# A change to a kernel

A Trainium2 kernel in Tile for eight cores. Each change is traced through the code before it is run; then its result is given, and at the end why.

## The inputs

From the reference program:

~~~python
kernel_name = 'mk_sandwich_d1_jaxref_r8_d1d55c'
~~~

The reference program's inputs, by name, type and shape, before any split over the cores:

~~~text
L0_attn_x: bfloat16 [4, 1024, 128]
L0_attn_W_dq: bfloat16 [128, 32]
L0_attn_W_uq: bfloat16 [32, 128]
L0_attn_W_dkv: bfloat16 [128, 32]
L0_attn_W_uk: bfloat16 [32, 128]
L0_attn_W_uv: bfloat16 [32, 128]
L0_attn_W_o: bfloat16 [128, 128]
L0_ffn_wqkv: bfloat16 [2, 128, 1536]
L0_ffn_q_scale: bfloat16 [2, 64]
L0_ffn_k_scale: bfloat16 [2, 64]
L0_ffn_wo: bfloat16 [2, 512, 128]
L0_ffn_ln_g: bfloat16 [2, 128]
L0_ffn_ln_b: bfloat16 [2, 128]
L0_ffn_w1: bfloat16 [2, 128, 682]
L0_ffn_b1: bfloat16 [2, 682]
L0_ffn_w2: bfloat16 [2, 341, 128]
L0_ffn_b2: bfloat16 [2, 128]
~~~

## The kernel

This version passes the check below.

~~~python
import ml_dtypes
import numpy as np
import concourse.bass as bass
from concourse import mybir
BF = mybir.dt.bfloat16
F32 = mybir.dt.float32
ACT = mybir.ActivationFunctionType
ALU = mybir.AluOpType
S = 1024
T = 580
BASE1 = 448
NEG = -1e30
CHUNKS = [(0, 256), (256, 324)]
def input_shard_spec():
    return {
        "L0_attn_x": (("core_a", "core_b"), None, None),
        "L0_attn_W_uq": (None, "hbm"),
        "L0_attn_W_uk": (None, "hbm"),
        "L0_attn_W_uv": (None, "hbm"),
    }
def _tables():
    D = 64
    half_idx = np.arange(0, D, 2, dtype=np.float64)
    inv = 1.0 / 10000.0 ** (half_idx / D)
    base = (half_idx + 0.4 * D) / (1.4 * D)
    out = np.zeros((2, 4, 128, T), np.float64)
    for h in range(2):
        t = np.arange(T) + h * BASE1
        f = inv[:, None] * t[None, :]
        power = (t - 512) / 32.0
        sc = base[:, None] ** power[None, :]
        c, s = np.cos(f), np.sin(f)
        cq = np.concatenate([c * sc, c * sc], 0)
        sq = np.concatenate([-s * sc, s * sc], 0)
        ck = np.concatenate([c / sc, c / sc], 0)
        sk = np.concatenate([-s / sc, s / sc], 0)
        for i, a in enumerate((cq, sq, ck, sk)):
            out[h, i] = np.concatenate([a, a], 0)
    return out.astype(ml_dtypes.bfloat16)
def _consts():
    ident = np.eye(128)
    r = np.arange(64)[:, None]
    q = np.arange(64)[None, :]
    cur = np.where(q >= r, 0.0, NEG)
    prev = np.where(r >= q, 0.0, NEG)
    none = np.full((64, 64), NEG)
    ev, od, ev0 = np.concatenate([cur, prev]), np.concatenate([prev, cur]), np.concatenate([cur, none])
    rep = lambda m: np.tile(m[:, None, :], (1, 4, 1)).reshape(128, 256)
    mask = np.concatenate([rep(ev), rep(od)], 1)
    mask0 = np.concatenate([rep(ev0), rep(od)], 1)
    k = np.arange(128)[:, None]
    tri = np.where(k <= np.arange(128)[None, :], 0.0, NEG)
    selg = np.zeros((128, 256))
    selg[:64, 14] = 1
    selg[64:, 15] = 1
    etop = np.zeros((128, 128))
    etop[:64, :64] = np.eye(64)
    ebot = ident - etop
    onesp = np.zeros((128, 4, 32))
    for a in range(4):
        onesp[:, a, 8 * a:8 * a + 8] = 1
    c = np.concatenate([ident, tri, onesp.reshape(128, 128), np.zeros((128, 128)), etop, ebot, np.ones((128, 128)), mask, mask0, selg], 1)
    selb = np.zeros((128, 8, 128))
    for t in range(8):
        selb[2 * t, t, :64] = 1
        selb[2 * t + 1, t, 64:] = 1
    return c.astype(ml_dtypes.bfloat16), selb.reshape(128, 1024).astype(ml_dtypes.bfloat16)
def kernel(tc, ins, outs):
    nc = tc.nc
    out = outs[0]
    g = {k.replace("L0_attn_", "a_").replace("L0_ffn_", "f_"): v for k, v in ins.items()}
    PE, DVE, AC, PL, SP = nc.tensor, nc.vector, nc.scalar, nc.gpsimd, nc.sync
    mm = PE.matmul
    pid = nc.partition_id()
    half = pid % 2
    tab_np = _tables()
    cst_np, selb_np = _consts()
    tab_d = nc.inline_tensor(tab_np, name="ropetab")
    cst_d = nc.inline_tensor(cst_np, name="cst")
    selb_d = nc.inline_tensor(selb_np, name="selbt")
    x = g["a_x"]
    BLK = [(b * 128, min(128, T - b * 128)) for b in range(5)]
    import contextlib
    st = contextlib.ExitStack()
    with st:
        cp = st.enter_context(tc.sbuf_pool(name="const", bufs=1))
        wk = st.enter_context(tc.sbuf_pool(name="work", bufs=3))
        sm = st.enter_context(tc.sbuf_pool(name="small", bufs=4))
        def ct(shape, name, dt=BF):
            return cp.tile(shape, dt, name=name)
        xall = ct([128, 8, 128], "xall")
        SP.dma_start(out=xall[:, 0:4, :], in_=x[0, 0:512, :].rearrange("(b p) c -> p b c", p=128))
        wd = ct([128, 64], "wd")
        AC.dma_start(out=wd[:, 0:32], in_=g["a_W_dq"][:, :])
        AC.dma_start(out=wd[:, 32:64], in_=g["a_W_dkv"][:, :])
        cst = ct([128, cst_np.shape[1]], "cst")
        SP.dma_start(out=cst[:, 0:512], in_=cst_d[:, 0:512])
        wu = ct([64, 64], "wu")
        AC.dma_start(out=wu[0:32, :], in_=g["a_W_uq"][:, :])
        AC.dma_start(out=wu[32:64, :], in_=g["a_W_uk"][:, :])
        wuv = ct([64, 64], "wuv")
        AC.dma_start(out=wuv[32:64, :], in_=g["a_W_uv"][:, :])
        SP.dma_start(out=xall[:, 4:8, :], in_=x[0, 512:1024, :].rearrange("(b p) c -> p b c", p=128))
        cs_ = lambda i: cst[:, 128 * i:128 * i + 128]
        ident, tri, zer, etop, ebot, ones = cs_(0), cs_(1), cs_(3), cs_(4), cs_(5), cs_(6)
        onesp = cs_(2).rearrange("p (t c) -> p t c", c=32)
        maskA, mask0, selg = cst[:, 896:1408], cst[:, 1408:1920], cst[:, 1920:2176]
        eps = ct([128, 1], "eps", F32)
        DVE.memset(eps[:], 1e-5)
        zf = ct([128, 512], "zf")
        DVE.memset(zf[:], 0)
        wup = ct([64, 2, 128], "wup")
        DVE.memset(wup[:], 0)
        VP = ct([128, 8, 8, 32], "VP")
        PL.memset(VP[:, 0:4], 0)
        PL.memset(VP[:, 4:8], 0)
        for p0 in (0, 32):
            w_ = wu[p0:p0 + 32, :].rearrange("p (a j d) -> p a j d", a=2, d=8)
            A_ = wup[p0:p0 + 32, 0, :].rearrange("p (j s) -> p j s", s=32)
            B_ = wup[p0:p0 + 32, 1, :].rearrange("p (j s) -> p j s", s=32)
            DVE.tensor_copy(out=A_[:, :, 0:8], in_=w_[:, 0, :, :])
            DVE.tensor_copy(out=B_[:, 2:4, 0:8], in_=w_[:, 1, 0:2, :])
            DVE.tensor_copy(out=B_[:, 0:2, 0:8], in_=w_[:, 1, 2:4, :])
        def rstd_of(mv, n, m=128):
            r = sm.tile([128, 8], F32, name="rstd")
            AC.activation(out=r[0:m, 0:n], in_=mv[0:m, 0:n, 1], func=ACT.Ln, bias=eps[0:m, :])
            AC.activation(out=r[0:m, 0:n], in_=r[0:m, 0:n], func=ACT.Exp, scale=-0.5)
            return r
        def stats(src, mv, i, m):
            bs = sm.tile([128, 6], F32, name="bnst")
            DVE.bn_stats(out=bs[0:m, :], in_=src)
            DVE.bn_aggr(out=mv[0:m, i, :], in_=bs[0:m, :])
        def lnorm_block(src, m, dst, mv, r, i):
            DVE.tensor_scalar(out=dst, in0=src, scalar1=mv[0:m, i, 0:1], scalar2=r[0:m, i:i + 1], op0=ALU.subtract, op1=ALU.mult)
        AC.preload_act_table_set("natural_log_exp_and_others")
        SL = 1028
        QT = ct([128, 2, S], "QT")
        KT = ct([128, 2, S], "KT")
        every = ct([64, 8, SL], "every")
        OT = ct([64, SL], "OT")
        xnT = ct([128, S], "xnT")
        cT = ct([64, S], "cT")
        DVE.memset(OT[:, S:SL], 0)
        def load_rest():
            L = {}
            L["xown"] = xown = ct([128, 5, 128], "xown")
            SP.dma_start(out=xown[:, 0:4, :], in_=x[0, bass.ds(half * BASE1, 512), :].rearrange("(b p) c -> p b c", p=128))
            SP.dma_start(out=xown[0:64, 4, :], in_=x[0, bass.ds(half * BASE1 + 512, 64), :])
            SP.dma_start(out=xown[64:68, 4, :], in_=x[0, 576:580, :])
            L["woa"] = woa = ct([64, 2, 128], "woa")
            SP.dma_start(out=woa[:], in_=g["a_W_o"][:, :].rearrange("(r p) c -> p r c", p=64))
            SP.dma_start(out=cst[:, 512:2176], in_=cst_d[:, 512:2176])
            L["selb"] = ct([128, 1024], "selb")
            SP.dma_start(out=L["selb"][:], in_=selb_d[:, :])
            qk4 = ct([4, 64], "qk4")
            SP.dma_start(out=qk4[0:2, :], in_=g["f_q_scale"][:, :])
            SP.dma_start(out=qk4[2:4, :], in_=g["f_k_scale"][:, :])
            vec6 = ct([6, 128], "vec6")
            SP.dma_start(out=vec6[0:2, :], in_=g["f_ln_g"][:, :])
            SP.dma_start(out=vec6[2:4, :], in_=g["f_ln_b"][:, :])
            SP.dma_start(out=vec6[4:6, :], in_=g["f_b2"][:, :])
            b1r = ct([2, 682], "b1r")
            SP.dma_start(out=b1r[:], in_=g["f_b1"][:, :])
            tabs = ct([128, 4, T], "tabs")
            SP.dma_start(out=tabs[:], in_=tab_d[bass.ds(half, 1), :, :, :].rearrange("o k p t -> p (o k) t"))
            for nm, shp in (("wq", [128, 1536]), ("wsw", [128, 16, 2, 32]), ("wo", [128, 4, 128]), ("w1", [128, 682]), ("w2", [114, 3, 128])):
                L[nm] = [ct(shp, f"{nm}{l}") for l in range(2)]
            for l in range(2):
                SP.dma_start(out=L["wq"][l][:], in_=g["f_wqkv"][l, :, :])
                wv_ = L["wq"][l][:, 0:1024].rearrange("p (h two d) -> p h two d", two=2, d=32)
                PL.tensor_copy(out=L["wsw"][l][:, :, 0, :], in_=wv_[:, :, 1, :])
                PL.tensor_copy(out=L["wsw"][l][:, :, 1, :], in_=wv_[:, :, 0, :])
                SP.dma_start(out=L["wo"][l][:], in_=g["f_wo"][l, :, :].rearrange("(c p) n -> p c n", p=128))
                SP.dma_start(out=L["w1"][l][:], in_=g["f_w1"][l, :, :])
                SP.dma_start(out=L["w2"][l][0:114, 0:2, :], in_=g["f_w2"][l, 0:228, :].rearrange("(c p) n -> p c n", p=114))
                SP.dma_start(out=L["w2"][l][0:113, 2, :], in_=g["f_w2"][l, 228:341, :])
                SP.dma_start(out=L["w2"][l][113:114, 2, :], in_=g["f_b2"][l:l + 1, :])
            svd = ct([4, 2, 2, 64], "svd")
            for r in range(2):
                DVE.tensor_copy(out=svd[:, 0, r, :], in_=qk4[:])
                DVE.tensor_copy(out=svd[:, 1, r, 0:32], in_=qk4[:, 32:64])
                DVE.tensor_copy(out=svd[:, 1, r, 32:64], in_=qk4[:, 0:32])
            vp = spt([128, 64])
            mm(vp[:, 0:4], lhsT=svd[:, 0, :, :].rearrange("p r d -> p (r d)"), rhs=ident[0:4, 0:4], start=True, stop=True)
            mm(vp[:, 4:8], lhsT=svd[:, 1, :, :].rearrange("p r d -> p (r d)"), rhs=ident[0:4, 0:4], start=True, stop=True)
            mm(vp[:, 8:14], lhsT=vec6[:], rhs=ident[0:6, 0:6], start=True, stop=True)
            i = 14
            for h2 in range(2):
                for (o_, n_) in HC:
                    mm(vp[0:n_, i:i + 2], lhsT=b1r[:, 341 * h2 + o_:341 * h2 + o_ + n_], rhs=ident[0:2, 0:2], start=True, stop=True)
                    i += 2
            vt_ = ct([128, 32], "vecT", F32)
            DVE.tensor_copy(out=vt_[:, 0:14], in_=vp[:, 0:14])
            DVE.tensor_copy(out=vt_[0:113, 14:26], in_=vp[0:113, 14:26])
            DVE.tensor_copy(out=vt_[96:114, 14:18], in_=vp[96:114, 14:18])
            DVE.tensor_copy(out=vt_[96:114, 20:24], in_=vp[96:114, 20:24])
            L["col"] = lambda i: vt_[:, i:i + 1]
            L["tabl"] = [ct([128, 4, T], "tabl0"), tabs]
            for l in range(2):
                for i, c_ in enumerate((l, 4 + l, 2 + l, 6 + l)):
                    DVE.tensor_scalar(out=L["tabl"][l][:, i, :], in0=tabs[:, i, :], scalar1=vt_[:, c_:c_ + 1], scalar2=None, op0=ALU.mult)
            return L
        HC = [(0, 114), (114, 114), (228, 113)]
        cc_ctx = []
        with tc.psum_pool(name="ps1", bufs=1) as ps1:
            def spt(shape=[128, 2, 512], dt=F32):
                return ps1.tile(shape, dt, name="sp", bufs=3)
            def prologue(hb):
                mv = sm.tile([128, 4, 2], F32, name="mv1")
                for b in range(4):
                    stats(xall[:, 4 * hb + b, :], mv, b, 128)
                r = rstd_of(mv, 4)
                yield
                tp = spt([128, 512], BF)
                for b in range(4):
                    xn = wk.tile([128, 128], BF, name="xn")
                    lnorm_block(xall[:, 4 * hb + b, :], 128, xn[:], mv, r, b)
                    PE.transpose(tp[:, 128 * b:128 * b + 128], xn[:], ident)
                cs = slice(512 * hb, 512 * hb + 512)
                DVE.tensor_copy(out=xnT[:, cs], in_=tp[:])
                yield
                cps = spt([64, 512])
                mm(cps[:], lhsT=wd[:], rhs=xnT[:, cs], start=True, stop=True)
                DVE.tensor_copy(out=cT[:, cs], in_=cps[:])
                yield
                if hb == 0:
                    for ab in range(2):
                        for p0, dst in ((0, QT), (32, KT)):
                            pp = spt([128, 512])
                            mm(pp[:], lhsT=wup[p0:p0 + 32, ab, :], rhs=cT[p0:p0 + 32, cs], start=True, stop=True)
                            e = DVE.tensor_copy if p0 == 0 else AC.copy
                            e(out=dst[:, ab, cs], in_=pp[:])
                else:
                    for p0, dst in ((0, QT), (32, KT)):
                        pp = spt()
                        for ab in range(2):
                            mm(pp[:, ab, :], lhsT=wup[p0:p0 + 32, ab, :], rhs=cT[p0:p0 + 32, cs], start=True, stop=True)
                        DVE.tensor_copy(out=dst[:, :, cs], in_=pp[:])
                        yield
                vp_ = spt([128, 4, 64])
                for b in range(4):
                    mm(vp_[:, b, :], lhsT=cT[32:64, 512 * hb + 128 * b:512 * hb + 128 * b + 128], rhs=wuv[32:64, :], start=True, stop=True)
                for a in range(2):
                    for j in range(4):
                        DVE.tensor_copy(out=VP[:, 4 * hb:4 * hb + 4, 4 * a + j, 8 * j:8 * j + 8], in_=vp_[:, :, 32 * a + 8 * j:32 * a + 8 * j + 8])
                yield
            def attn1(qc, side):
                od = ps1.tile([128, 512], F32, name="od", bufs=2)
                nkb = 4 * (qc + 1)
                step = 0
                for kb in range(nkb):
                    q0 = max(0, 128 * kb - 512 * qc)
                    n = 512 - q0
                    diag = kb >= 4 * qc
                    for j in range(4):
                        sp = spt()
                        for ab, rt in ((0, j), (1, (j + 2) % 4)):
                            rr = slice(32 * rt, 32 * rt + 32)
                            mm(sp[:, ab, 0:n], lhsT=KT[rr, ab, 128 * kb:128 * kb + 128], rhs=QT[rr, ab, 512 * qc + q0:512 * qc + 512], start=True, stop=not diag, tile_position=(32 * rt, 0))
                        if diag:
                            for ab in range(2):
                                mm(sp[:, ab, 0:128], lhsT=ident, rhs=tri, start=False, stop=True)
                        pt = wk.tile([128, 2, 512], BF, name="pt", bufs=4)
                        AC.activation(out=pt[:, :, 0:n], in_=sp[:, :, 0:n], func=ACT.Exp, scale=float(1.0 / np.sqrt(8.0)))
                        fl = dict(start=(kb == 0 and j == 0), stop=(kb == nkb - 1 and j == 3))
                        mm(od[0:32, q0:512], lhsT=VP[:, kb, j, :], rhs=pt[:, 0, 0:n], tile_position=(0, 0), **fl)
                        mm(od[32:64, q0:512], lhsT=VP[:, kb, 4 + j, :], rhs=pt[:, 1, 0:n], tile_position=(0, 32), **fl)
                        mm(od[64:96, q0:512], lhsT=onesp[:, j, :], rhs=pt[:, 0, 0:n], tile_position=(0, 64), **fl)
                        mm(od[96:128, q0:512], lhsT=onesp[:, j, :], rhs=pt[:, 1, 0:n], tile_position=(0, 96), **fl)
                        if not fl["stop"]:
                            mm(od[:, 384:512], lhsT=zf[:, 0:128], rhs=zf[:, 0:128], start=False, stop=False, skip_group_check=True)
                        step += 1
                        if side is not None and step % 2 == 0:
                            next(side, None)
                ld = wk.tile([64, 512], F32, name="ld", bufs=2)
                AC.activation(out=ld[:], in_=od[64:128, :], func=ACT.Ln)
                AC.activation(out=ld[:], in_=ld[:], func=ACT.Exp, scale=-1.0)
                DVE.tensor_tensor(out=OT[:, 512 * qc:512 * qc + 512], in0=od[0:64, :], in1=ld[:], op=ALU.mult)
            for i in range(36):
                if i % 12 == 0:
                    wf = ps1.tile([128, 512], F32, name="od", bufs=2)
                mm(wf[:], lhsT=zf[:, 0:128], rhs=zf[:], start=True, stop=True)
            for _ in prologue(0):
                pass
            attn1(0, prologue(1))
            L = load_rest()
            attn1(1, None)
        with tc.collective(replica_groups=[list(range(8))], shared_outs=[every[:]], sems=2) as cc:
            i0 = cc.remote_dma_broadcast_einops(every[:, :, 0:512], OT[:, 0:512], remote_sem=cc.sems[0], repeat="R p f -> S p R f")
            i1 = cc.remote_dma_broadcast_einops(every[:, :, 512:SL], OT[:, 512:SL], remote_sem=cc.sems[1], repeat="R p f -> S p R f")
            cc.wait_inc(cc.sems[0], i0, acquire=[every[:, :, 0:512]])
            cc.wait_inc(cc.sems[1], i1, acquire=[every[:, :, 512:SL]])
        xown, woa, selb, b2r, col = L["xown"], L["woa"], L["selb"], None, L["col"]
        wq, wsw, wo, w1, w2, tabl = (L[k] for k in ("wq", "wsw", "wo", "w1", "w2", "tabl"))
        lng = lambda l: col(8 + l)
        lnb = lambda l: col(10 + l)
        b2c = lambda l: col(12 + l)
        b1 = lambda l, i, n: col(14 + 2 * i + l)[0:n, :]
        ps = st.enter_context(tc.psum_pool(name="ps2", bufs=1))
        def pst(shape, dt=F32, name="mm", bufs=5):
            return ps.tile(shape, dt, name=name, bufs=bufs)
        XS = [ct([128, 64 + T + 2], f"XS{l}") for l in range(2)]
        kT = [ct([128, 4, 64 + T], f"kT{l}") for l in range(2)]
        qT = [ct([128, 4, T], f"qT{l}") for l in range(2)]
        VO = [ct([128, 5, 512], f"VO{l}") for l in range(2)]
        VE = [ct([128, 6, 512], f"VE{l}") for l in range(2)]
        OTn = [ct([128, 4, 1 + T], f"OTn{l}") for l in range(2)]
        hT2 = [ct([128, T], f"hT2{l}") for l in range(2)]
        uT = [ct([114, 3, T], f"uT{l}") for l in range(2)]
        z1 = ct([128, 5, 128], "z1", F32)
        for l in range(2):
            PL.memset(XS[l][:, 0:65], 0)
            PL.memset(XS[l][:, 64 + T:66 + T], 0)
            PL.memset(kT[l][:, :, 0:64], 0)
            PL.memset(OTn[l][:, :, 0:1], 0)
            PL.memset(VE[l][64:128, 0, :], 0)
            PL.memset(uT[l][96:114, 2, :], 1.0)
        pp_ = PE.partition_id()
        ebase = (pp_ // 2) * (2 * SL) + (pp_ % 2) * BASE1
        evf = every[:].rearrange("p r f -> p (r f)")
        x1 = ct([128, 5, 128], "x1", F32)
        def cblks(c):
            u0, n = CHUNKS[c]
            return [(b, ub, m) for b, (ub, m) in enumerate(BLK) if u0 <= ub < u0 + n]
        xa = pst([128, 512], name="ss", bufs=1)
        xb = pst([128, 2, 512], name="sp", bufs=1)
        ys = [xa[:, 0:128], xa[:, 128:256], xb[:, 0, 0:128], xb[:, 0, 128:256], xb[:, 1, 0:128]]
        mvas = [sm.tile([128, 3, 2], F32, name="mvc") for _ in range(2)]
        mvbs = [sm.tile([128, 3, 2], F32, name="mvd") for _ in range(2)]
        for mv in mvas + mvbs:
            DVE.memset(mv[:], 1.0)
        for b, (ub, m) in enumerate(BLK):
            for r in range(2):
                mm(ys[b][0:m, :], lhsT=evf[:, bass.ds(ebase + r * SL + ub, m)], rhs=woa[:, r, :], start=(r == 0), stop=(r == 1))
        def stage_x(c):
            u0, n = CHUNKS[c]
            blks = cblks(c)
            k = len(blks)
            mva, mvb = mvas[c], mvbs[c]
            for i, (b, ub, m) in enumerate(blks):
                stats(ys[b][0:m, :], mva, i, m)
            ra = rstd_of(mva, k)
            yield
            for i, (b, ub, m) in enumerate(blks):
                DVE.scalar_tensor_tensor(out=z1[0:m, b, :], in0=ys[b][0:m, :], scalar=ra[0:m, i:i + 1], in1=xown[0:m, b, :], op0=ALU.mult, op1=ALU.add)
                stats(z1[0:m, b, :], mvb, i, m)
            rb = rstd_of(mvb, k)
            yield
            tp = pst([128, 512], BF)
            for i, (b, ub, m) in enumerate(blks):
                hn = wk.tile([128, 128], BF, name="hn")
                lnorm_block(z1[0:m, b, :], m, hn[0:m, :], mvb, rb, i)
                PE.transpose(tp[:, 128 * i:128 * i + m], hn[0:m, :], ident[0:m, 0:m])
            e = DVE.tensor_copy if c == 0 else AC.copy
            e(out=XS[0][0:64, 64 + u0:64 + u0 + n], in_=tp[0:64, 0:n])
            e(out=XS[0][64:128, 65 + u0:65 + u0 + n], in_=tp[64:128, 0:n])
            mr = sm.tile([128, 3], F32, name="mr", bufs=2)
            PL.tensor_tensor(out=mr[:, 0:k], in0=mva[:, 0:k, 0], in1=ra[:, 0:k], op=ALU.mult)
            for i, (b, ub, m) in enumerate(blks):
                PL.tensor_scalar(out=x1[0:m, b, :], in0=z1[0:m, b, :], scalar1=mr[0:m, i:i + 1], scalar2=None, op0=ALU.subtract)
            yield
        s0, s1 = stage_x(0), stage_x(1)
        for _ in range(3):
            next(s0)
            next(s1)
        for i in range(60):
            if i % 20 == 0:
                wf = pst([128, 512])
            mm(wf[:, 0:128], lhsT=zf[:, 0:128], rhs=zf[:, 0:128], start=True, stop=True)
        res = ct([128, 5, 128], "res")
        PL.memset(res[:, 4, :], 0)
        def stage_a(l, c):
            u0, n = CHUNKS[c]
            X = XS[l]
            hx = X[:, 64 + u0:64 + u0 + n]
            ss = pst([128, 512], name="ss", bufs=1)
            sums = []
            for t in range(8):
                A = pst([128, 512])
                mm(A[:, 0:n], lhsT=wq[l][:, 128 * t:128 * t + 128], rhs=hx, start=True, stop=True)
                B = pst([128, 512])
                mm(B[:, 0:n], lhsT=wsw[l][:, 2 * t:2 * t + 2, :, :].rearrange("p a b c -> p (a b c)"), rhs=hx, start=True, stop=True)
                sq = wk.tile([128, 324], BF, name="sq")
                ab_ = wk.tile([128, 324], BF, name="ab")
                AC.copy(out=ab_[:, 0:n], in_=A[:, 0:n])
                AC.activation(out=sq[:, 0:n], in_=A[:, 0:n], func=ACT.Square)
                mm(ss[:, 0:n], lhsT=selg[:, 14 - 2 * t:142 - 2 * t], rhs=sq[:, 0:n], start=(t == 0), stop=(t == 7))
                i = 0 if t < 4 else 2
                a_ = wk.tile([128, 324], BF, name="ra")
                b_ = wk.tile([128, 324], BF, name="rb")
                DVE.tensor_tensor(out=a_[:, 0:n], in0=ab_[:, 0:n], in1=tabl[l][:, i, u0:u0 + n], op=ALU.mult)
                DVE.tensor_tensor(out=b_[:, 0:n], in0=B[:, 0:n], in1=tabl[l][:, i + 1, u0:u0 + n], op=ALU.mult)
                s_ = wk.tile([128, 324], BF, name="rs", bufs=12)
                PL.tensor_tensor(out=s_[:, 0:n], in0=a_[:, 0:n], in1=b_[:, 0:n], op=ALU.add)
                sums.append(s_)
            rc = wk.tile([128, 324], F32, name="rc")
            DVE.tensor_scalar_max(rc[:, 0:n], ss[:, 0:n], 1e-24)
            rl = wk.tile([128, 324], F32, name="rl")
            AC.activation(out=rl[:, 0:n], in_=rc[:, 0:n], func=ACT.Ln)
            rn = wk.tile([128, 324], BF, name="rn")
            AC.activation(out=rn[:, 0:n], in_=rl[:, 0:n], func=ACT.Exp, scale=-0.5)
            for t in (4, 0, 5, 1, 6, 2, 7, 3):
                R = pst([128, 512])
                mm(R[:, 0:n], lhsT=selb[:, 128 * t:128 * t + 128], rhs=rn[:, 0:n], start=True, stop=True)
                dst = qT[l][:, t, u0:u0 + n] if t < 4 else kT[l][:, t - 4, 64 + u0:64 + u0 + n]
                DVE.tensor_tensor(out=dst, in0=R[:, 0:n], in1=sums[t][:, 0:n], op=ALU.mult)
        def stage_v(l, c):
            X = XS[l]
            for b, ub, m in cblks(c):
                vps = pst([128, 512])
                mm(vps[0:m, :], lhsT=X[:, 64 + ub:64 + ub + m], rhs=wq[l][:, 1024:1536], start=True, stop=True)
                AC.copy(out=VO[l][0:m, b, :], in_=vps[0:m, :])
                PL.tensor_copy(out=VE[l][0:64, b, :], in_=VO[l][0:64, b, :])
                if m == 128:
                    PL.tensor_copy(out=VE[l][64:128, b + 1, :], in_=VO[l][64:128, b, :])
        def stage_b(l, c):
            groups = []
            for b, ub, m in cblks(c):
                ws = [(2 * b, 64, 128)]
                nq = min(64, T - 64 * (2 * b + 1))
                ws.append((2 * b + 1, nq, 64 + nq))
                groups.append((b, ws))
            pend = None
            def fin(b, ws, pt):
                ncol = sum(4 * nq for _, nq, _ in ws)
                ot = pst([128, 512])
                dn = pst([128, 512])
                for par in range(2):
                    c0 = 0
                    for wi, (w, nq, nk) in enumerate(ws):
                        mm(dn[64 * par:64 * par + 64, c0:c0 + 4 * nq], lhsT=ones[0:nk, 0:64], rhs=pt[0:nk, par, c0:c0 + 4 * nq], start=True, stop=True)
                        c0 += 4 * nq
                for par in range(2):
                    c0 = 0
                    for wi, (w, nq, nk) in enumerate(ws):
                        V_ = VE[l] if wi == 0 else VO[l]
                        for hp in range(4):
                            h = 2 * hp + par
                            mm(ot[64 * par:64 * par + 64, c0:c0 + nq], lhsT=V_[0:nk, b, 64 * h:64 * h + 64], rhs=pt[0:nk, par, c0:c0 + nq], start=True, stop=True)
                            c0 += nq
                ld = wk.tile([128, 512], F32, name="lld")
                AC.activation(out=ld[:, 0:ncol], in_=dn[:, 0:ncol], func=ACT.Ln)
                AC.activation(out=ld[:, 0:ncol], in_=ld[:, 0:ncol], func=ACT.Exp, scale=-1.0)
                c0 = 0
                for wi, (w, nq, nk) in enumerate(ws):
                    DVE.tensor_tensor(out=OTn[l][:, :, 1 + 64 * w:1 + 64 * w + nq], in0=ot[:, c0:c0 + 4 * nq].rearrange("p (h q) -> p h q", q=nq), in1=ld[:, c0:c0 + 4 * nq].rearrange("p (h q) -> p h q", q=nq), op=ALU.mult)
                    c0 += 4 * nq
            for b, ws in groups:
                ncol = sum(4 * nq for _, nq, _ in ws)
                sp = pst([128, 2, 512], name="sp", bufs=1)
                mk = mask0 if b == 0 else maskA
                for par in range(2):
                    c0 = 0
                    for wi, (w, nq, nk) in enumerate(ws):
                        mrhs = mk[:, 256 * wi:256 * wi + 256].rearrange("p (h q) -> p h q", q=64)[:, :, 0:nq]
                        mm(sp[:, par, c0:c0 + 4 * nq].rearrange("p (h q) -> p h q", q=nq), lhsT=ident, rhs=mrhs, start=(wi == 0), stop=False, skip_group_check=True)
                        c0 += 4 * nq
                for wi, (w, nq, nk) in enumerate(ws):
                    for hp in range(4):
                        c0 = 256 * wi + hp * nq
                        for par in range(2):
                            pr = slice(64 * par, 64 * par + 64)
                            last = wi == len(ws) - 1 and hp == 3
                            qx = qT[l][pr, hp, 64 * w:64 * w + nq]
                            if wi == 1:
                                mm(sp[0:nk, par, c0:c0 + nq], lhsT=kT[l][pr, hp, 64 * w:64 * w + nk], rhs=qx, start=False, stop=last, skip_group_check=True)
                            else:
                                for hf in range(2):
                                    kk = 64 * (w + 1 - hf)
                                    mm(sp[64 * hf:64 * hf + 64, par, c0:c0 + nq], lhsT=kT[l][pr, hp, kk:kk + 64], rhs=qx, start=False, stop=last, skip_group_check=True, tile_position=(64 * par, 64 * hf))
                pt = wk.tile([128, 2, 512], BF, name="lpt")
                AC.activation(out=pt[:, :, 0:ncol], in_=sp[:, :, 0:ncol], func=ACT.Exp, scale=8.0)
                if pend:
                    fin(*pend)
                pend = (b, ws, pt)
            fin(*pend)
        def ln_chunk(srcs, mvname="mvc"):
            mv = sm.tile([128, 3, 2], F32, name=mvname)
            DVE.memset(mv[:], 1.0)
            for i, (s_, m) in enumerate(srcs):
                stats(s_, mv, i, m)
            return mv, rstd_of(mv, len(srcs))
        def stage_c(l, c):
            X = XS[l]
            u0, n = CHUNKS[c]
            blks = cblks(c)
            Hs = [pst([128, 128]) for _ in blks]
            for i, (b, ub, m) in enumerate(blks):
                for hf in range(2):
                    cs = slice(64 * hf, 64 * hf + 64)
                    for hp in range(4):
                        mm(Hs[i][0:m, cs], lhsT=OTn[l][:, hp, 1 + ub - hf:1 + ub - hf + m], rhs=wo[l][:, hp, cs], start=(hp == 0), stop=False)
                    mm(Hs[i][0:m, cs], lhsT=X[:, 64 + ub:64 + ub + m], rhs=ident[:, cs], start=False, stop=True)
            mv, r = ln_chunk([(Hs[i][0:m, :], m) for i, (b, ub, m) in enumerate(blks)])
            tp = pst([128, 512], BF)
            for i, (b, ub, m) in enumerate(blks):
                hn = wk.tile([128, 128], BF, name="hn")
                lnorm_block(Hs[i][0:m, :], m, hn[0:m, :], mv, r, i)
                PE.transpose(tp[:, 128 * i:128 * i + m], hn[0:m, :], ident[0:m, 0:m])
            DVE.tensor_scalar(out=hT2[l][:, u0:u0 + n], in0=tp[:, 0:n], scalar1=lng(l), scalar2=lnb(l), op0=ALU.mult, op1=ALU.add)
        def stage_d(l, c):
            u0, n = CHUNKS[c]
            for c_, (o_, n_) in enumerate(HC):
                G = pst([128, 512])
                mm(G[0:n_, 0:n], lhsT=w1[l][:, 341 + o_:341 + o_ + n_], rhs=hT2[l][:, u0:u0 + n], start=True, stop=True)
                gl = wk.tile([114, 324], BF, name="gl")
                AC.activation(out=gl[0:n_, 0:n], in_=G[0:n_, 0:n], func=ACT.Gelu, bias=b1(l, 3 + c_, n_))
                Ap = pst([128, 512])
                mm(Ap[0:n_, 0:n], lhsT=w1[l][:, o_:o_ + n_], rhs=hT2[l][:, u0:u0 + n], start=True, stop=True)
                DVE.scalar_tensor_tensor(out=uT[l][0:n_, c_, u0:u0 + n], in0=Ap[0:n_, 0:n], scalar=b1(l, c_, n_), in1=gl[0:n_, 0:n], op0=ALU.add, op1=ALU.mult)
            AC.preload_act_table_set("natural_log_exp_and_others")
        def stage_e(l, c):
            X = XS[l]
            u0, n = CHUNKS[c]
            if l == 0:
                xo = pst([128, 512])
                for hp in range(4):
                    mm(xo[:, 0:n], lhsT=wo[l][:, hp, :], rhs=OTn[l][:, hp, 1 + u0:1 + u0 + n], start=(hp == 0), stop=False)
                mm(xo[:, 0:n], lhsT=etop, rhs=X[:, 64 + u0:64 + u0 + n], start=False, stop=False)
                mm(xo[:, 0:n], lhsT=ebot, rhs=X[:, 65 + u0:65 + u0 + n], start=False, stop=False)
                for c_, (o_, n_) in enumerate(HC):
                    mm(xo[:, 0:n], lhsT=w2[l][0:114, c_, :], rhs=uT[l][0:114, c_, u0:u0 + n], start=False, stop=(c_ == 2))
                DVE.tensor_copy(out=XS[1][0:64, 64 + u0:64 + u0 + n], in_=xo[0:64, 0:n])
                DVE.tensor_copy(out=XS[1][64:128, 65 + u0:65 + u0 + n], in_=xo[64:128, 0:n])
            else:
                blks = cblks(c)
                Ys = [pst([128, 128]) for _ in blks]
                for i, (b, ub, m) in enumerate(blks):
                    for hp in range(4):
                        mm(Ys[i][0:m, :], lhsT=OTn[l][:, hp, 1 + ub:1 + ub + m], rhs=wo[l][:, hp, :], start=(hp == 0), stop=False)
                    mm(Ys[i][0:m, :], lhsT=X[:, 64 + ub:64 + ub + m], rhs=etop, start=False, stop=False)
                    mm(Ys[i][0:m, :], lhsT=X[:, 65 + ub:65 + ub + m], rhs=ebot, start=False, stop=False)
                    for c_, (o_, n_) in enumerate(HC):
                        mm(Ys[i][0:m, :], lhsT=uT[l][0:114, c_, ub:ub + m], rhs=w2[l][0:114, c_, :], start=False, stop=(c_ == 2))
                mv, r = ln_chunk([(Ys[i][0:m, :], m) for i, (b, ub, m) in enumerate(blks)])
                for i, (b, ub, m) in enumerate(blks):
                    t = wk.tile([128, 128], F32, name="t1")
                    lnorm_block(Ys[i][0:m, :], m, t[0:m, :], mv, r, i)
                    DVE.tensor_tensor(out=res[0:m, b, :], in0=t[0:m, :], in1=x1[0:m, b, :], op=ALU.add)
        allr = [ct([128, 8, 256], "allr0"), ct([128, 8, 384], "allr1")]
        engs = [SP, AC]
        def gather(c):
            A_ = allr[c]
            nb = 2 + c
            with tc.collective(replica_groups=[list(range(8))], shared_outs=[A_[:]], sems=1) as cc:
                (recv,) = cc.sems
                inc = cc.remote_dma_broadcast_einops(A_[:], res[:, 2 * c:2 * c + nb, :].rearrange("p b c -> p (b c)"), remote_sem=recv, repeat="R p f -> S p R f")
                cc.wait_inc(recv, inc, acquire=[A_[:]])
            V = A_[:].rearrange("p (t h) (b c) -> p h t b c", h=2, c=128)
            def st_(e, h, b0, k, p0, m, t0):
                for i in range(k):
                    o = out[:, t0 + i * m:t0 + i * m + m, :].rearrange("t p c -> p t c")
                    e.dma_start(out=o, in_=V[p0:p0 + m, h, :, b0 + i, :])
            if c == 0:
                st_(SP, 0, 0, 2, 0, 128, 0)
                st_(SP, 1, 1, 1, 4, 124, 580)
            else:
                st_(SP, 0, 0, 2, 0, 128, 256)
                st_(AC, 1, 0, 2, 0, 128, 704)
                st_(SP, 0, 2, 1, 0, 68, 512)
                st_(AC, 1, 2, 1, 0, 64, 960)
        with tc.manual_schedule(engines={mybir.EngineType.Activation}):
            stage_a(0, 0)
            stage_v(0, 0)
            stage_b(0, 0)
            stage_a(0, 1)
            stage_c(0, 0)
            stage_d(0, 0)
            stage_e(0, 0)
            stage_v(0, 1)
            stage_b(0, 1)
            stage_a(1, 0)
            stage_v(1, 0)
            stage_c(0, 1)
            stage_d(0, 1)
            stage_e(0, 1)
            stage_b(1, 0)
            stage_a(1, 1)
            stage_c(1, 0)
            stage_d(1, 0)
            stage_e(1, 0)
            gather(0)
            stage_v(1, 1)
            stage_b(1, 1)
            stage_c(1, 1)
            stage_d(1, 1)
            stage_e(1, 1)
        gather(1)
~~~

## The check

Each version is built for the chip and then run in the instruction-level simulator with its race detector on. The run must end, and the outputs must be finite and agree with the reference within bounds. A version can fail by a data race, a semaphore race, a deadlock, NaN or inf, wrong values, a read of memory that it has not written, or a refusal by the build. The simulator fills memory that was never written with NaN and refuses most reads of bytes that still belong to an earlier tile. Tile gives a tile its slot at its first write; tiles of one tag take their slots in the order in which the code first writes them, while other ready work may be reordered; a deadlock over slots is found when the kernel is built.

## Change 1, to the kernel above

~~~diff
--- before.py
+++ after.py
@@ -49,7 +49,7 @@
     mask = np.concatenate([rep(ev), rep(od)], 1)
     mask0 = np.concatenate([rep(ev0), rep(od)], 1)
     k = np.arange(128)[:, None]
-    tri = np.where(k <= np.arange(128)[None, :], 0.0, NEG)
+    tri = np.where(k <= np.arange(128)[None, :], 1.0, 0.0)
     selg = np.zeros((128, 256))
     selg[:64, 14] = 1
     selg[64:, 15] = 1
@@ -88,30 +88,35 @@
         sm = st.enter_context(tc.sbuf_pool(name="small", bufs=4))
         def ct(shape, name, dt=BF):
             return cp.tile(shape, dt, name=name)
-        xall = ct([128, 8, 128], "xall")
+        st1 = contextlib.ExitStack()
+        p1 = st1.enter_context(tc.sbuf_pool(name="attn", bufs=1))
+        def ct1(shape, name, dt=BF):
+            return p1.tile(shape, dt, name=name)
+        xall = ct1([128, 8, 128], "xall")
         SP.dma_start(out=xall[:, 0:4, :], in_=x[0, 0:512, :].rearrange("(b p) c -> p b c", p=128))
-        wd = ct([128, 64], "wd")
+        wd = ct1([128, 64], "wd")
         AC.dma_start(out=wd[:, 0:32], in_=g["a_W_dq"][:, :])
         AC.dma_start(out=wd[:, 32:64], in_=g["a_W_dkv"][:, :])
         cst = ct([128, cst_np.shape[1]], "cst")
         SP.dma_start(out=cst[:, 0:512], in_=cst_d[:, 0:512])
-        wu = ct([64, 64], "wu")
+        wu = ct1([64, 64], "wu")
         AC.dma_start(out=wu[0:32, :], in_=g["a_W_uq"][:, :])
         AC.dma_start(out=wu[32:64, :], in_=g["a_W_uk"][:, :])
-        wuv = ct([64, 64], "wuv")
+        wuv = ct1([64, 64], "wuv")
         AC.dma_start(out=wuv[32:64, :], in_=g["a_W_uv"][:, :])
         SP.dma_start(out=xall[:, 4:8, :], in_=x[0, 512:1024, :].rearrange("(b p) c -> p b c", p=128))
         cs_ = lambda i: cst[:, 128 * i:128 * i + 128]
         ident, tri, zer, etop, ebot, ones = cs_(0), cs_(1), cs_(3), cs_(4), cs_(5), cs_(6)
         onesp = cs_(2).rearrange("p (t c) -> p t c", c=32)
+        tri2 = tri.unsqueeze(1).to_broadcast([128, 2, 128])
         maskA, mask0, selg = cst[:, 896:1408], cst[:, 1408:1920], cst[:, 1920:2176]
         eps = ct([128, 1], "eps", F32)
         DVE.memset(eps[:], 1e-5)
         zf = ct([128, 512], "zf")
         DVE.memset(zf[:], 0)
-        wup = ct([64, 2, 128], "wup")
+        wup = ct1([64, 2, 128], "wup")
         DVE.memset(wup[:], 0)
-        VP = ct([128, 8, 8, 32], "VP")
+        VP = ct1([128, 8, 8, 32], "VP")
         PL.memset(VP[:, 0:4], 0)
         PL.memset(VP[:, 4:8], 0)
         for p0 in (0, 32):
@@ -134,12 +139,12 @@
             DVE.tensor_scalar(out=dst, in0=src, scalar1=mv[0:m, i, 0:1], scalar2=r[0:m, i:i + 1], op0=ALU.subtract, op1=ALU.mult)
         AC.preload_act_table_set("natural_log_exp_and_others")
         SL = 1028
-        QT = ct([128, 2, S], "QT")
-        KT = ct([128, 2, S], "KT")
+        QT = ct1([128, 2, S], "QT")
+        KT = ct1([128, 2, S], "KT")
         every = ct([64, 8, SL], "every")
         OT = ct([64, SL], "OT")
-        xnT = ct([128, S], "xnT")
-        cT = ct([64, S], "cT")
+        xnT = ct1([128, S], "xnT")
+        cT = ct1([64, S], "cT")
         DVE.memset(OT[:, S:SL], 0)
         def load_rest():
             L = {}
@@ -180,7 +185,7 @@
                 DVE.tensor_copy(out=svd[:, 0, r, :], in_=qk4[:])
                 DVE.tensor_copy(out=svd[:, 1, r, 0:32], in_=qk4[:, 32:64])
                 DVE.tensor_copy(out=svd[:, 1, r, 32:64], in_=qk4[:, 0:32])
-            vp = spt([128, 64])
+            vp = pgt([128, 64])
             mm(vp[:, 0:4], lhsT=svd[:, 0, :, :].rearrange("p r d -> p (r d)"), rhs=ident[0:4, 0:4], start=True, stop=True)
             mm(vp[:, 4:8], lhsT=svd[:, 1, :, :].rearrange("p r d -> p (r d)"), rhs=ident[0:4, 0:4], start=True, stop=True)
             mm(vp[:, 8:14], lhsT=vec6[:], rhs=ident[0:6, 0:6], start=True, stop=True)
@@ -205,91 +210,146 @@
         with tc.psum_pool(name="ps1", bufs=1) as ps1:
             def spt(shape=[128, 2, 512], dt=F32):
                 return ps1.tile(shape, dt, name="sp", bufs=3)
-            def prologue(hb):
+            def pgt(shape=[128, 512], dt=F32):
+                return ps1.tile(shape, dt, name="pg", bufs=1)
+            def stats4(hb):
                 mv = sm.tile([128, 4, 2], F32, name="mv1")
                 for b in range(4):
                     stats(xall[:, 4 * hb + b, :], mv, b, 128)
-                r = rstd_of(mv, 4)
+                return mv, rstd_of(mv, 4)
+            def norm4(hb, mv, r):
+                xn = p1.tile([128, 4, 128], BF, name="xn", bufs=2)
+                for b in range(4):
+                    lnorm_block(xall[:, 4 * hb + b, :], 128, xn[:, b, :], mv, r, b)
+                return xn
+            def vcopy(hb, vp_):
+                for a in range(2):
+                    for j in range(4):
+                        DVE.tensor_copy(out=VP[:, 4 * hb:4 * hb + 4, 4 * a + j, 8 * j:8 * j + 8], in_=vp_[:, :, 32 * a + 8 * j:32 * a + 8 * j + 8])
+            def vmm(hb, vp_):
+                for b in range(4):
+                    mm(vp_[:, b, :], lhsT=cT[32:64, 512 * hb + 128 * b:512 * hb + 128 * b + 128], rhs=wuv[32:64, :], start=True, stop=True)
+            def side1():
+                cs = slice(512, 1024)
+                mv, r = stats4(1)
                 yield
-                tp = spt([128, 512], BF)
+                xn = norm4(1, mv, r)
+                yield
+                tp = pgt([128, 512], BF)
                 for b in range(4):
-                    xn = wk.tile([128, 128], BF, name="xn")
-                    lnorm_block(xall[:, 4 * hb + b, :], 128, xn[:], mv, r, b)
-                    PE.transpose(tp[:, 128 * b:128 * b + 128], xn[:], ident)
-                cs = slice(512 * hb, 512 * hb + 512)
+                    PE.transpose(tp[:, 128 * b:128 * b + 128], xn[:, b, :], ident)
                 DVE.tensor_copy(out=xnT[:, cs], in_=tp[:])
                 yield
+                cps = pgt([64, 512])
+                mm(cps[:], lhsT=wd[:], rhs=xnT[:, cs], start=True, stop=True)
+                DVE.tensor_copy(out=cT[:, cs], in_=cps[:])
+                yield
+                for ab in range(2):
+                    for p0, dst in ((0, QT), (32, KT)):
+                        pp = pgt()
+                        mm(pp[:], lhsT=wup[p0:p0 + 32, ab, :], rhs=cT[p0:p0 + 32, cs], start=True, stop=True)
+                        DVE.tensor_copy(out=dst[:, ab, cs], in_=pp[:])
+                        yield
+                vp_ = pgt([128, 4, 64])
+                vmm(1, vp_)
+                vcopy(1, vp_)
+                yield
+            def attn1(qc, od, side):
+                units = []
+                nkb = 4 * (qc + 1)
+                for kb in range(nkb):
+                    q0 = max(0, 128 * kb - 512 * qc)
+                    n = 512 - q0
+                    for js in ([[0], [1], [2], [3]] if n > 256 else [[0, 1], [2, 3]]):
+                        units.append((kb, js, n, q0))
+                sps, pts = {}, {}
+                def do_s(i):
+                    kb, js, n, q0 = units[i]
+                    sp = spt()
+                    for jj, j in enumerate(js):
+                        for ab, rt in ((0, j), (1, (j + 2) % 4)):
+                            rr = slice(32 * rt, 32 * rt + 32)
+                            mm(sp[:, ab, jj * n:jj * n + n], lhsT=KT[rr, ab, 128 * kb:128 * kb + 128], rhs=QT[rr, ab, 512 * qc + q0:512 * qc + 512], start=True, stop=True, tile_position=(32 * rt, 0))
+                    nn = n * len(js)
+                    pt = p1.tile([128, 2, 512], BF, name="pt", bufs=4)
+                    AC.activation(out=pt[:, :, 0:nn], in_=sp[:, :, 0:nn], func=ACT.Exp, scale=float(1.0 / np.sqrt(8.0)))
+                    if kb >= 4 * qc:
+                        for jj in range(len(js)):
+                            v = pt[:, :, jj * n:jj * n + 128]
+                            DVE.tensor_tensor(out=v, in0=v, in1=tri2, op=ALU.mult)
+                    pts[i] = pt
+                def do_pv(i):
+                    kb, js, n, q0 = units[i]
+                    pt = pts.pop(i)
+                    for jj, j in enumerate(js):
+                        fl = dict(start=(i == 0 and jj == 0), stop=(i == len(units) - 1 and jj == len(js) - 1))
+                        c = slice(jj * n, jj * n + n)
+                        mm(od[0:32, q0:512], lhsT=VP[:, kb, j, :], rhs=pt[:, 0, c], tile_position=(0, 0), **fl)
+                        mm(od[32:64, q0:512], lhsT=VP[:, kb, 4 + j, :], rhs=pt[:, 1, c], tile_position=(0, 32), **fl)
+                        mm(od[64:96, q0:512], lhsT=onesp[:, j, :], rhs=pt[:, 0, c], tile_position=(0, 64), **fl)
+                        mm(od[96:128, q0:512], lhsT=onesp[:, j, :], rhs=pt[:, 1, c], tile_position=(0, 96), **fl)
+                        if jj == 0:
+                            mm(od[0:32, 384:512], lhsT=zf[:, 0:32], rhs=zf[:, 0:128], start=False, stop=False, skip_group_check=True, tile_position=(0, 0))
+                N = len(units)
+                for i in range(min(3, N)):
+                    do_s(i)
+                for i in range(N):
+                    do_pv(i)
+                    if i + 3 < N:
+                        do_s(i + 3)
+                    if side is not None:
+                        next(side, None)
+            def norm_out(qc, od):
+                ld = p1.tile([64, 512], F32, name="ld", bufs=2)
+                AC.activation(out=ld[:], in_=od[64:128, :], func=ACT.Ln)
+                AC.activation(out=ld[:], in_=ld[:], func=ACT.Exp, scale=-1.0)
+                DVE.tensor_tensor(out=OT[:, 512 * qc:512 * qc + 512], in0=od[0:64, :], in1=ld[:], op=ALU.mult)
+            with tc.manual_schedule(engines={mybir.EngineType.PE}):
+                wf = ps1.tile([128, 512], F32, name="od", bufs=1)
+                def fill(k, n=512):
+                    for _ in range(k):
+                        mm(wf[:, 0:n], lhsT=zf[:, 0:128], rhs=zf[:, 0:n], start=True, stop=True)
+                mv, r = stats4(0)
+                xn = norm4(0, mv, r)
+                tp = spt([128, 512], BF)
+                cs = slice(0, 512)
+                fill(13)
+                for b in range(4):
+                    PE.transpose(tp[:, 128 * b:128 * b + 128], xn[:, b, :], ident)
+                    fill(1, 256)
+                DVE.tensor_copy(out=xnT[:, cs], in_=tp[:])
+                fill(2)
                 cps = spt([64, 512])
                 mm(cps[:], lhsT=wd[:], rhs=xnT[:, cs], start=True, stop=True)
                 DVE.tensor_copy(out=cT[:, cs], in_=cps[:])
-                yield
-                if hb == 0:
-                    for ab in range(2):
-                        for p0, dst in ((0, QT), (32, KT)):
-                            pp = spt([128, 512])
-                            mm(pp[:], lhsT=wup[p0:p0 + 32, ab, :], rhs=cT[p0:p0 + 32, cs], start=True, stop=True)
-                            e = DVE.tensor_copy if p0 == 0 else AC.copy
-                            e(out=dst[:, ab, cs], in_=pp[:])
-                else:
+                fill(3)
+                for ab in range(2):
                     for p0, dst in ((0, QT), (32, KT)):
-                        pp = spt()
-                        for ab in range(2):
-                            mm(pp[:, ab, :], lhsT=wup[p0:p0 + 32, ab, :], rhs=cT[p0:p0 + 32, cs], start=True, stop=True)
-                        DVE.tensor_copy(out=dst[:, :, cs], in_=pp[:])
-                        yield
-                vp_ = spt([128, 4, 64])
-                for b in range(4):
-                    mm(vp_[:, b, :], lhsT=cT[32:64, 512 * hb + 128 * b:512 * hb + 128 * b + 128], rhs=wuv[32:64, :], start=True, stop=True)
-                for a in range(2):
-                    for j in range(4):
-                        DVE.tensor_copy(out=VP[:, 4 * hb:4 * hb + 4, 4 * a + j, 8 * j:8 * j + 8], in_=vp_[:, :, 32 * a + 8 * j:32 * a + 8 * j + 8])
-                yield
-            def attn1(qc, side):
-                od = ps1.tile([128, 512], F32, name="od", bufs=2)
-                nkb = 4 * (qc + 1)
-                step = 0
-                for kb in range(nkb):
-                    q0 = max(0, 128 * kb - 512 * qc)
-                    n = 512 - q0
-                    diag = kb >= 4 * qc
-                    for j in range(4):
-                        sp = spt()
-                        for ab, rt in ((0, j), (1, (j + 2) % 4)):
-                            rr = slice(32 * rt, 32 * rt + 32)
-                            mm(sp[:, ab, 0:n], lhsT=KT[rr, ab, 128 * kb:128 * kb + 128], rhs=QT[rr, ab, 512 * qc + q0:512 * qc + 512], start=True, stop=not diag, tile_position=(32 * rt, 0))
-                        if diag:
-                            for ab in range(2):
-                                mm(sp[:, ab, 0:128], lhsT=ident, rhs=tri, start=False, stop=True)
-                        pt = wk.tile([128, 2, 512], BF, name="pt", bufs=4)
-                        AC.activation(out=pt[:, :, 0:n], in_=sp[:, :, 0:n], func=ACT.Exp, scale=float(1.0 / np.sqrt(8.0)))
-                        fl = dict(start=(kb == 0 and j == 0), stop=(kb == nkb - 1 and j == 3))
-                        mm(od[0:32, q0:512], lhsT=VP[:, kb, j, :], rhs=pt[:, 0, 0:n], tile_position=(0, 0), **fl)
-                        mm(od[32:64, q0:512], lhsT=VP[:, kb, 4 + j, :], rhs=pt[:, 1, 0:n], tile_position=(0, 32), **fl)
-                        mm(od[64:96, q0:512], lhsT=onesp[:, j, :], rhs=pt[:, 0, 0:n], tile_position=(0, 64), **fl)
-                        mm(od[96:128, q0:512], lhsT=onesp[:, j, :], rhs=pt[:, 1, 0:n], tile_position=(0, 96), **fl)
-                        if not fl["stop"]:
-                            mm(od[:, 384:512], lhsT=zf[:, 0:128], rhs=zf[:, 0:128], start=False, stop=False, skip_group_check=True)
-                        step += 1
-                        if side is not None and step % 2 == 0:
-                            next(side, None)
-                ld = wk.tile([64, 512], F32, name="ld", bufs=2)
-                AC.activation(out=ld[:], in_=od[64:128, :], func=ACT.Ln)
-                AC.activation(out=ld[:], in_=ld[:], func=ACT.Exp, scale=-1.0)
-                DVE.tensor_tensor(out=OT[:, 512 * qc:512 * qc + 512], in0=od[0:64, :], in1=ld[:], op=ALU.mult)
-            for i in range(36):
-                if i % 12 == 0:
-                    wf = ps1.tile([128, 512], F32, name="od", bufs=2)
-                mm(wf[:], lhsT=zf[:, 0:128], rhs=zf[:], start=True, stop=True)
-            for _ in prologue(0):
-                pass
-            attn1(0, prologue(1))
-            L = load_rest()
-            attn1(1, None)
+                        pp = spt([128, 512])
+                        mm(pp[:], lhsT=wup[p0:p0 + 32, ab, :], rhs=cT[p0:p0 + 32, cs], start=True, stop=True)
+                        e = DVE.tensor_copy if p0 == 0 else AC.copy
+                        e(out=dst[:, ab, cs], in_=pp[:])
+                    fill(2)
+                vp_ = pgt([128, 4, 64])
+                vmm(0, vp_)
+                vcopy(0, vp_)
+                fill(2)
+                od0 = ps1.tile([128, 512], F32, name="od", bufs=1)
+                attn1(0, od0, side1())
+                norm_out(0, od0)
+                L = load_rest()
+                od1 = pgt()
+                attn1(1, od1, None)
+                norm_out(1, od1)
         with tc.collective(replica_groups=[list(range(8))], shared_outs=[every[:]], sems=2) as cc:
             i0 = cc.remote_dma_broadcast_einops(every[:, :, 0:512], OT[:, 0:512], remote_sem=cc.sems[0], repeat="R p f -> S p R f")
             i1 = cc.remote_dma_broadcast_einops(every[:, :, 512:SL], OT[:, 512:SL], remote_sem=cc.sems[1], repeat="R p f -> S p R f")
             cc.wait_inc(cc.sems[0], i0, acquire=[every[:, :, 0:512]])
             cc.wait_inc(cc.sems[1], i1, acquire=[every[:, :, 512:SL]])
+        st1.close()
+        p2 = st.enter_context(tc.sbuf_pool(name="layers", bufs=1))
+        def ct2(shape, name, dt=BF):
+            return p2.tile(shape, dt, name=name)
         xown, woa, selb, b2r, col = L["xown"], L["woa"], L["selb"], None, L["col"]
         wq, wsw, wo, w1, w2, tabl = (L[k] for k in ("wq", "wsw", "wo", "w1", "w2", "tabl"))
         lng = lambda l: col(8 + l)
@@ -299,15 +359,15 @@
         ps = st.enter_context(tc.psum_pool(name="ps2", bufs=1))
         def pst(shape, dt=F32, name="mm", bufs=5):
             return ps.tile(shape, dt, name=name, bufs=bufs)
-        XS = [ct([128, 64 + T + 2], f"XS{l}") for l in range(2)]
-        kT = [ct([128, 4, 64 + T], f"kT{l}") for l in range(2)]
-        qT = [ct([128, 4, T], f"qT{l}") for l in range(2)]
-        VO = [ct([128, 5, 512], f"VO{l}") for l in range(2)]
-        VE = [ct([128, 6, 512], f"VE{l}") for l in range(2)]
-        OTn = [ct([128, 4, 1 + T], f"OTn{l}") for l in range(2)]
-        hT2 = [ct([128, T], f"hT2{l}") for l in range(2)]
-        uT = [ct([114, 3, T], f"uT{l}") for l in range(2)]
-        z1 = ct([128, 5, 128], "z1", F32)
+        XS = [ct2([128, 64 + T + 2], f"XS{l}") for l in range(2)]
+        kT = [ct2([128, 4, 64 + T], f"kT{l}") for l in range(2)]
+        qT = [ct2([128, 4, T], f"qT{l}") for l in range(2)]
+        VO = [ct2([128, 5, 512], f"VO{l}") for l in range(2)]
+        VE = [ct2([128, 6, 512], f"VE{l}") for l in range(2)]
+        OTn = [ct2([128, 4, 1 + T], f"OTn{l}") for l in range(2)]
+        hT2 = [ct2([128, T], f"hT2{l}") for l in range(2)]
+        uT = [ct2([114, 3, T], f"uT{l}") for l in range(2)]
+        z1 = ct2([128, 5, 128], "z1", F32)
         for l in range(2):
             PL.memset(XS[l][:, 0:65], 0)
             PL.memset(XS[l][:, 64 + T:66 + T], 0)
@@ -318,7 +378,7 @@
         pp_ = PE.partition_id()
         ebase = (pp_ // 2) * (2 * SL) + (pp_ % 2) * BASE1
         evf = every[:].rearrange("p r f -> p (r f)")
-        x1 = ct([128, 5, 128], "x1", F32)
+        x1 = ct2([128, 5, 128], "x1", F32)
         def cblks(c):
             u0, n = CHUNKS[c]
             return [(b, ub, m) for b, (ub, m) in enumerate(BLK) if u0 <= ub < u0 + n]
@@ -367,7 +427,7 @@
             if i % 20 == 0:
                 wf = pst([128, 512])
             mm(wf[:, 0:128], lhsT=zf[:, 0:128], rhs=zf[:, 0:128], start=True, stop=True)
-        res = ct([128, 5, 128], "res")
+        res = ct2([128, 5, 128], "res")
         PL.memset(res[:, 4, :], 0)
         def stage_a(l, c):
             u0, n = CHUNKS[c]
@@ -537,7 +597,7 @@
                     t = wk.tile([128, 128], F32, name="t1")
                     lnorm_block(Ys[i][0:m, :], m, t[0:m, :], mv, r, i)
                     DVE.tensor_tensor(out=res[0:m, b, :], in0=t[0:m, :], in1=x1[0:m, b, :], op=ALU.add)
-        allr = [ct([128, 8, 256], "allr0"), ct([128, 8, 384], "allr1")]
+        allr = [ct2([128, 8, 256], "allr0"), ct2([128, 8, 384], "allr1")]
         engs = [SP, AC]
         def gather(c):
             A_ = allr[c]
~~~

### Trace

1. Inventory of the diff, in order.
   - `tri` changes from 0/NEG to 1.0/0.0.
   - A pool "attn" (`p1`, `ct1`) takes `xall`, `wd`, `wu`, `wuv`, `wup`, `VP`, `QT`, `KT`, `xnT`, `cT`, and the `xn`, `pt` and `ld` tiles.
   - `tri2`, a broadcast view [128, 2, 128], is added.
   - `load_rest` takes `vp` from `pgt` in place of `spt`.
   - PSUM tags become sp with 3 slots of two banks, pg with 1 slot and od with 1 slot.
   - The prologue splits into straight code for half 0 and a generator `side1` for half 1.
   - `attn1` becomes units with a lookahead of three; small blocks put two `j` values in one `sp` tile; the mask becomes a VectorE multiply on `pt`; the zero matmul narrows to `od[0:32, 384:512]`.
   - A manual PE schedule wraps this phase.
   - `st1.close()` comes before a pool "layers" (`p2`) holding the later buffers, `res` and `allr` included.

2. The mask. Does the new `tri` still have an additive reader? `mm(sp[:, ab, 0:128], lhsT=ident, rhs=tri...)` is removed and only `tri2` uses it. Partition is key k and column is query, with 1 where k <= q. The multiply takes `pt[:, :, jj * n:jj * n + 128]`, and `q0 = max(0, 128 * kb - 512 * qc)` makes the first 128 columns of each head the diagonal block. Both inputs are bf16 in SBUF and start at partition 0. Masked scores now pass through Exp unmasked, but these are plain products of projections of normalised rows, scaled by 1/sqrt(8), so overflow is not indicated. The denominator also uses the multiplied `pt`. This hunk is sound.

3. Pools and names. `st1` opens after `cp`, `wk`, `sm` and closes after `ps1` has left, so the order nests. `load_rest` runs inside `ps1`, after `pgt` has been defined. After the close, are any attn tiles read? The later code reads `every`, `cst`, `zf`, `eps`, `L` and `res`; `every`, `OT`, `zf`, `eps`, `cst` stay in `cp`. Could a peer write `allr` while this core still uses the attn bytes below it? A peer's gather needs its own copy of this core's `OT`, and the last columns of that `OT` follow this core's last attention matmul. The lifetimes do not cross.

4. PSUM space: sp 3 × 2 = 6 banks, pg 1, od 1, total 8. That fits exactly.

5. Slot cycles. The od tag holds `wf`, then `od0`; the last `fill(2)` is before the first write of `od0`, and PE is in code order. The pg tag runs `vp_`, side1's `tp`, `cps`, four `pp`, `vp_`, then `vp` of `load_rest`, then `od1`. Each earlier one is drained by VectorE copies that do not need a later PE instruction. The sp tag: `do_s(0..2)` fills three slots, and `do_s(3)` needs only unit 0's activation. The pt tag: at `do_s(i + 3)`, units i+1 to i+3 are live, three of four. No cycle appears.

6. Does side1 finish before `attn1(1)`? Units for qc=0: kb 0 (n=512) gives 4, kb 1 (n=384) gives 4, kb 2 (n=256) gives 2, kb 3 (n=128) gives 2: N=12. The yields are stats, norm, tp, cps, four of pp and one of vp, nine in all. Twelve `next` calls therefore write the second half of `QT`, `KT`, `VP` before unit 0 of qc=1.

7. The `od` accumulation. At i=0, jj=0 each of four quadrants gets start=True over columns 0:512. The zero matmul adds zero in quadrant 0 with start=False. The last unit holds `j` = 2 and 3, so stop falls on jj=1 and the zero matmul at jj=0 precedes it. All five matmuls contract over 128 rows and differ only in column tile, which may share a bank. No fault here.

8. The paired scores. Take qc=0, unit 8: kb=2, q0=256, n=256, js=[0, 1]. The line `mm(sp[:, ab, jj * n:jj * n + n], lhsT=KT[rr, ab, ...], ..., start=True, stop=True, tile_position=(32 * rt, 0))` issues:
   - j=0, ab=0, rt=0: row tile 0, bank 0, columns 0:256;
   - j=0, ab=1, rt=2: row tile 64, bank 1, columns 0:256;
   - j=1, ab=0, rt=1: row tile 32, bank 0, columns 256:512;
   - j=1, ab=1, rt=3: row tile 96, bank 1, columns 256:512.

   The columns end at 512, so bounds hold. Does clearing bits at the second start hurt? Nothing accumulates there, so not by itself.

9. Are the first and third writes ordered in time? Both cover all four quadrants of bank 0, from row tiles 0 and 32. The Trainium skill's page on TensorE says matmuls at non-conflicting row groups run concurrently, starting about 4 ns apart though they complete in order. Its page "PSUM — Partial Sum Buffer" says different row tiles may not access one bank at the same time, that software must order them, and that doing so raises a collision. Disjoint columns do not help, since the collision goes by bank and quadrant.

10. Could anything close that? Between the two stands only the row-64 matmul into bank 1, which conflicts with neither. No VectorE or ScalarE dependency lies between them: the activation comes after the `jj` loop. The manual schedule fixes PE issue order, and issue order is not enough across row tiles. Tile inserts only queue order between two TensorE writes of one tile.

11. Was this present before? The old tile held one j, so bank 0 had row tile j and bank 1 row tile (j+2)%4. The diagonal's extra matmul used all 128 rows, thus overlapping the row tile and having to follow it. In `stage_b`, bank `par` gets only row half 64*par, plus full-row mask matmuls. The pairing is therefore the first place with two disjoint row tiles in one bank. It recurs in units 8 to 11 for qc=0, and for kb 6 and 7 with qc=1.

12. Remaining places. `vmm` uses only rows 32:64 within its bank, `pp` tiles each use one p0, and `vp` of `load_rest` uses only the first rows. `norm_out` reads od quadrants 2 and 3, all written at i=0. These close.

13. Weighing: arithmetic, slots and lifetimes hold. The fault met is the pair of unordered score matmuls from row tiles 0 and 32 into one bank, first at unit 8 of qc=0 and independent of scheduling. The forecast is a PSUM bank conflict reported as a race; the doubt is whether the simulator's detector models row-tile concurrency.

Verdict before the run: it fails with a data race (chance of passing: 29 in 100).

### Result

The version failed with a data race.

~~~text
concourse.bass_interp.WorkerRaceCondition: Worker process crashed during simulation: 1 (exit code 1), 2 (exit code 1), 3 (exit code 1), 4 (exit code 1), 5 (exit code 1), 6 (exit code 1), 7 (exit code 1), 8 (exit code 1)
Worker 1 raised bass_rust.PsumBankConflict: PSUM bank conflict (core 0): PE WRITE(sp_350) and the earlier PE WRITE(sp_350) both use PSUM bank 5, partitions 0-31, and nothing orders them: the earlier instruction is PE instruction #188 and engine PE is only synchronized with PE instructions through #160. PSUM collision: two Tensor Engine matmuls from different row tiles (stationary operands at SBUF partitions 0 and 32, tiling mode 32x128) write the same PSUM bank quadrant (partitions 0-127 and 0-127) without ordering. The PE array runs different row tiles of one tiling mode concurrently; on trn2 [cut]
Prior Instruction I-351 :  PE Matmult out=[dt.float32@sp_350_set:[[1024, 128], [1, 256]]] in=[dt.bfloat16@QT_142_set+256:[[2048, 32], [1, 256]], dt.bfloat16@KT_143_set+256:[[2048, 32], [1, 128]]] start_tensor_calc=True stop_tensor_calc=True tile_size=(32, 128) tile_position=(0, 0) ldweights=False  layer=timed_kernel
Current Instruction I-353 :  PE Matmult out=[dt.float32@sp_350_set+256:[[1024, 128], [1, 256]]] in=[dt.bfloat16@QT_142_set+65792:[[2048, 32], [1, 256]], dt.bfloat16@KT_143_set+65792:[[2048, 32], [1, 128]]] start_tensor_calc=True stop_tensor_calc=True tile_size=(32, 128) tile_position=(32, 0) ldweights=False  layer=timed_kernel
Prior Instruction Traceback:
File "kernel.py", line 338, in kernel
attn1(0, od0, side1())
File "kernel.py", line 299, in attn1
do_s(i + 3)
File "kernel.py", line 272, in do_s
mm(sp[:, ab, jj * n:jj * n + n], lhsT=KT[rr, ab, 128 * kb:128 * kb + 128], rhs=QT[rr, ab, 512 * qc + q0:512 * qc + 512], start=True, stop=True, tile_po
~~~

## Trying a fix

Steps 8 to 10 found it: I-351 (`tile_position=(0, 0)`) and I-353 (`tile_position=(32, 0)`, `sp_350_set+256`) write bank 5 unordered. A repair must give each bank one row tile; pairing heads j and j+2 and swapping banks at `jj == 1` does so at every paired unit.

~~~diff
--- before.py
+++ after.py
@@ -261,5 +261,5 @@
                     q0 = max(0, 128 * kb - 512 * qc)
                     n = 512 - q0
-                    for js in ([[0], [1], [2], [3]] if n > 256 else [[0, 1], [2, 3]]):
+                    for js in ([[0], [1], [2], [3]] if n > 256 else [[0, 2], [1, 3]]):
                         units.append((kb, js, n, q0))
                 sps, pts = {}, {}
@@ -270,5 +270,5 @@
                         for ab, rt in ((0, j), (1, (j + 2) % 4)):
                             rr = slice(32 * rt, 32 * rt + 32)
-                            mm(sp[:, ab, jj * n:jj * n + n], lhsT=KT[rr, ab, 128 * kb:128 * kb + 128], rhs=QT[rr, ab, 512 * qc + q0:512 * qc + 512], start=True, stop=True, tile_position=(32 * rt, 0))
+                            mm(sp[:, (ab + jj) % 2, jj * n:jj * n + n], lhsT=KT[rr, ab, 128 * kb:128 * kb + 128], rhs=QT[rr, ab, 512 * qc + q0:512 * qc + 512], start=True, stop=True, tile_position=(32 * rt, 0))
                     nn = n * len(js)
                     pt = p1.tile([128, 2, 512], BF, name="pt", bufs=4)
@@ -285,8 +285,8 @@
                         fl = dict(start=(i == 0 and jj == 0), stop=(i == len(units) - 1 and jj == len(js) - 1))
                         c = slice(jj * n, jj * n + n)
-                        mm(od[0:32, q0:512], lhsT=VP[:, kb, j, :], rhs=pt[:, 0, c], tile_position=(0, 0), **fl)
-                        mm(od[32:64, q0:512], lhsT=VP[:, kb, 4 + j, :], rhs=pt[:, 1, c], tile_position=(0, 32), **fl)
-                        mm(od[64:96, q0:512], lhsT=onesp[:, j, :], rhs=pt[:, 0, c], tile_position=(0, 64), **fl)
-                        mm(od[96:128, q0:512], lhsT=onesp[:, j, :], rhs=pt[:, 1, c], tile_position=(0, 96), **fl)
+                        mm(od[0:32, q0:512], lhsT=VP[:, kb, j, :], rhs=pt[:, jj, c], tile_position=(0, 0), **fl)
+                        mm(od[32:64, q0:512], lhsT=VP[:, kb, 4 + j, :], rhs=pt[:, 1 - jj, c], tile_position=(0, 32), **fl)
+                        mm(od[64:96, q0:512], lhsT=onesp[:, j, :], rhs=pt[:, jj, c], tile_position=(0, 64), **fl)
+                        mm(od[96:128, q0:512], lhsT=onesp[:, j, :], rhs=pt[:, 1 - jj, c], tile_position=(0, 96), **fl)
                         if jj == 0:
                             mm(od[0:32, 384:512], lhsT=zf[:, 0:32], rhs=zf[:, 0:128], start=False, stop=False, skip_group_check=True, tile_position=(0, 0))
~~~

Heads 0 and 2 use only row tiles 0 and 64, heads 1 and 3 only 32 and 96. With the bank swap each bank keeps one row tile, so queue order suffices. Exp and the mask treat both banks alike, and the value matmuls follow the swap. Slots and tile counts stay the same. The remaining risk is a fault that the early stop hid, perhaps in the reuse of the attention pool's bytes by the layers pool. Chance of passing: 82 in 100.

The patched version passed the check.

The run confirms that one row tile per bank clears the reported conflict, and no second fault shows; the patched version was not run on a chip. The patch cures the fault, since the two row tiles no longer meet in a bank. Paired heads and PSUM slots are kept. A paired unit now spans two row tiles where it spanned four. The try's "A repair must give each bank one row tile" is too strict: an ordering of the two writes beyond queue order would also repair it. The printed code shows no other place to mend.

## Why change 1 failed

Writes from different row tiles of one tiling mode into one PSUM bank and quadrant need more than queue order. The message says so, and the Trainium skill's PSUM page measures error 1004 for such writes at four or more columns. Here there are 256, so a chip would be expected to raise it too (not run). Before the change, each `sp` tile of scores held one `j`, which gave each bank one 32-row tile, besides the diagonal's matmul over all 128 rows.

The trace in hindsight. The forecast before the failing run was right, and steps 8 to 10 decided it.

Step 3 is false in one clause: "the last columns of that `OT` follow this core's last attention matmul". Columns 1024:1028 come from the early `DVE.memset(OT[:, S:SL], 0)`; columns 512:1024 are the ones that follow, and one send carries 512:1028, so its conclusion stands.

Step 7 is loose where it says that the five matmuls "differ only in column tile": the zero matmul shares column tile (0, 0) with the first. All five contract over the same 128 rows, so no two row tiles meet there and its conclusion stands.

Step 12 is incomplete: "`norm_out` reads od quadrants 2 and 3" leaves out `in0=od[0:64, :]`, quadrants 0 and 1, which i=0 also writes.

Step 13's doubt is settled: the detector reports matmuls of different row tiles of one tiling mode that write the same bank quadrant without ordering. The patched version passed with the pools, slots and mask of the change in place, which agrees with the trace's finding no other fault in them.

To carry over. When a change packs several matmuls from 32-row or 64-row tiles of the array into one PSUM tile, list the row tile, the tiling mode and the bank of each; two different row tiles of one tiling mode in one bank and quadrant need an ordering that queue order does not give, even when their columns are disjoint.
